# A change to a kernel

A Trainium2 kernel in Tile. Each change is traced through the code before it is run; then its result is given, and at the end why.

## The inputs

From the reference program:

~~~python
kernel_name = 'mk_gnn_ffn_d4_gnn_r16_ae2ca6'
~~~

The reference program's inputs, by name, type and shape:

~~~text
x: float32 [3125, 256]
src: int32 [100000]
dst: int32 [100000]
edge_attr_2: float32 [100000, 2]
edge_attr_3: float32 [100000, 3]
edge_weight: float32 [100000]
L0_gnn_W: float32 [256, 256]
L0_gnn_b: float32 [256]
L0_gnn_W1: float32 [256, 256]
L0_gnn_b1: float32 [256]
L0_gnn_W2: float32 [256, 256]
L0_gnn_b2: float32 [256]
L0_ffn_router_w: float32 [8, 256]
L0_ffn_w1: float32 [8, 256, 256]
L0_ffn_b1: float32 [8, 256]
L0_ffn_w2: float32 [8, 256, 256]
L0_ffn_b2: float32 [8, 256]
L1_gnn_W_forward: float32 [64, 256]
L1_gnn_W_reverse: float32 [64, 256]
L1_gnn_attn_forward: float32 [1, 4, 64]
L1_ffn_Wr: float32 [256, 8]
L1_ffn_br: float32 [8]
L1_ffn_ln_g: float32 [8, 256]
L1_ffn_ln_b: float32 [8, 256]
L1_ffn_W1: float32 [8, 256, 1024]
L1_ffn_b1: float32 [8, 1024]
L1_ffn_W2: float32 [8, 1024, 256]
L1_ffn_b2: float32 [8, 256]
L2_gnn_W: float32 [256, 256]
L2_gnn_a_src: float32 [8, 32]
L2_gnn_a_dst: float32 [8, 32]
L2_gnn_edge_W: float32 [256, 3]
L2_gnn_edge_b: float32 [256]
L2_gnn_bias: float32 [256]
L2_ffn_Wg: float32 [8, 256]
L2_ffn_bg: float32 [8]
L2_ffn_W1: float32 [8, 1024, 256]
L2_ffn_b1: float32 [8, 1024]
L2_ffn_W2: float32 [8, 256, 1024]
L2_ffn_b2: float32 [8, 256]
L3_gnn_W: float32 [3, 256, 256]
L3_gnn_b: float32 [3, 256]
L3_ffn_gate_w: float32 [256, 8]
L3_ffn_gate_b: float32 [8]
L3_ffn_w1: float32 [8, 256, 1024]
L3_ffn_b1: float32 [8, 1024]
L3_ffn_w2: float32 [8, 1024, 256]
L3_ffn_b2: float32 [8, 256]
~~~

## The kernel

This version passes the check below. Parts that the changes do not touch are left out, as marked.

~~~python
import math
from contextlib import ExitStack, contextmanager
import concourse.bass as bass
import concourse.tile as tile
from concourse import mybir
from concourse._compat import with_exitstack
from concourse.bass import ds
from concourse import bass_isa
F32 = mybir.dt.float32
BF16 = mybir.dt.bfloat16
F32R = mybir.dt.float32r
I32 = mybir.dt.int32
AF = mybir.ActivationFunctionType
OP = mybir.AluOpType
AX = mybir.AxisListType
PE = mybir.EngineType.PE
SP = mybir.EngineType.SP
DVE = mybir.EngineType.DVE
ACT = mybir.EngineType.Activation
PSUM = bass.MemoryType.PSUM
DRAM = bass.MemoryType.DRAM
P = 128
N = 3125
NT = 25
LAST = N - (NT - 1) * P
D = 256
NE = 8
E = 100000
EP = 125
EC = 800
TP = 80
TC = E // TP
CH = 4
G = CH * P
NU = (E + NT * (G - 1)) // G
NCK = NU * CH
# ... lines 37 to 42 left out
NKB = (E // P + NBLK + NT * (CH - 1)) // CH * CH
# ... lines 44 to 49 left out
ER = 100
# ... lines 51 to 56 left out
GT = 256
# ... lines 58 to 64 left out
class Net:
    def __init__(self, ctx, tc, a, out):
        self.ctx, self.tc, self.nc, self.a, self.out = ctx, tc, tc.nc, a, out
        self.const = ctx.enter_context(tc.tile_pool(name="const", bufs=1))
        self.dram = ctx.enter_context(tc.tile_pool(name="dram", bufs=1, space=DRAM))
        self.small = ctx.enter_context(tc.tile_pool(name="small", bufs=2))
        self.n_loads = 0
    def constants(self):
        nc, const = self.nc, self.const
# ... lines 74 to 81 left out
        self.identb = const.tile([P, P], BF16, name="identb")
        nc.vector.tensor_copy(self.identb, self.ident)
        self.before = const.tile([P, P], F32, name="before")
        nc.vector.tensor_scalar(self.before, jmp, 0.0, None, op0=OP.is_gt)
# ... lines 86 to 107 left out
        nc.vector.tensor_scalar(out, in_, add, at_least, op0=OP.add, op1=OP.max)
        nc.scalar.activation(out, out, AF.Sqrt)
        nc.vector.reciprocal(out, out)
    def layernorm(self, src, dst, after=None):
# ... lines 112 to 117 left out
        for t0 in range(0, NT, 5):
            for t in range(t0, t0 + 5):
                st = self.small.tile([P, 6], F32, name="ln_st", bufs=4)
# ... lines 121 to 134 left out
    def transposed(self, src, dst, psum, n=NT):
# ... lines 136 to 147 left out
    def normal(self, prep, at, scale=None):
        nc, src = self.nc, self.x
# ... lines 150 to 152 left out
        def stats(t):
            if prep is not None:
                prep(t)
            st = self.small.tile([P, 6], F32, name="ln_st", bufs=4)
# ... lines 157 to 172 left out
        def row(t, out):
            nc.scalar.activation(out, src[:, t, :], AF.Identity, scale=rstd[:, t : t + 1],
                                 bias=far[:, t : t + 1])
        return [(at, stats), (at + 1, root), (at + 2, inverse)], at + 7, row, mv, rstd
    def front(self, pool, xn, psum, prep, each, first=None, then=()):
        nc = self.nc
        stages, at, norm, mv, rstd = self.normal(prep, 0 if first is None else 1)
        if first is not None:
            stages.append((0, first))
        rows, pts, xTs = {}, {}, {}
        def normed(t):
            rows[t] = pool.tile([P, D], F32, name="ln_x", bufs=3) if xn is None else xn[:, t, :]
            norm(t, rows[t])
        def turned(t):
            pts[t] = psum.tile([P, 2, P], F32, name="ps_tr", bufs=2)
            row = rows.pop(t)
            for k in range(2):
                nc.tensor.transpose(pts[t][:, k, :], row[:, k * P : (k + 1) * P], self.ident)
# ... lines 191 to 199 left out
    def split(self, pool, src, parts, name):
        nc = self.nc
        nc.vector.tensor_copy(parts[0], src)
        rest = pool.tile(list(src.shape), F32, name=name)
        nc.vector.tensor_tensor(rest, src, parts[0], op=OP.subtract)
        nc.vector.tensor_copy(parts[1], rest)
        nc.vector.tensor_tensor(rest, rest, parts[1], op=OP.subtract)
        nc.vector.tensor_copy(parts[2], rest)
    def one_hots(self, pool, name, out, of, n, bufs=2):
# ... lines 209 to 219 left out
    def in_order(self, *engines):
        traced = self.nc.cur_bb.bb.instructions
        before = traced[-1] if len(traced) else None
        yield
        start = next((i + 1 for i in reversed(range(len(traced))) if traced[i] is before), 0)
        last = {}
        for ins in list(traced[start:]):
            if ins.engine not in engines or isinstance(ins, mybir.InstTensorLoad):
                continue
            if ins.engine in last:
                self.tc.add_manual_dep(
                    ins, last[ins.engine].name,
                    mybir.DependencyInfo(mybir.DependencyClass.NoSync, mybir.DependencyReason.DATA),
                    reason="in the order written")
            last[ins.engine] = ins
    def load_regs(self, engine, of, u, n, after, most=NT - 1):
# ... lines 236 to 242 left out
    def load_reg(self, engine, u, after, of=None, most=NT - 1):
        return self.load_regs(engine, self.tid if of is None else of, u, 1, after, most)[0]
# ... lines 245 to 248 left out
    def sort_edges(self):
        nc, tc, a = self.nc, self.tc, self.a
        self.tables = self.dram.tile([2 * (E + G), 8], F32, name="sorted_d")
        with tc.tile_pool(name="sg", bufs=1) as keep:
            with tc.tile_pool(name="sd", bufs=1) as pool:
                self.x = self.const.tile([P, NT, D], F32, name="x")
                rows = [self.x.rearrange("p t d -> p (t d)")[:ER, i * EC // ER * EP : (i + 1) * EC // ER * EP]
                        .rearrange("p (r e) -> p r e", e=EP) for i in range(5)]
                self.rank_constants(pool)
                with tc.tile_pool(name="sl", bufs=1) as lp, \
                        tc.tile_pool(name="sd_ps", bufs=1, space=PSUM) as psum:
                    wrong = self.out_of_order(lp, psum, rows)
                self.blank_chunks(pool)
                v = nc.values_load(wrong[0:1, 0:1], min_val=0, max_val=E)
                with tc.If(v > 0):
                    self.table_of_edges(1)
                    self.sort_by_dst(self.tables[E + G :])
# ... lines 266 to 285 stand in the diff
        nc, tc, a = self.nc, self.tc, self.a
        table = self.tables[part * (E + G) : (part + 1) * (E + G)]
        def flat(name, w=1):
            return bass.AP(tensor=a[name].tensor, offset=a[name].offset, ap=[[TC * w, TP], [1, TC * w]])
        with tc.tile_pool(name="te", bufs=1) as pool:
            pay = pool.tile([TP, TC, 8], F32, name="pay_d")
            at = pool.tile([TP, TC, 3], F32, name="at")
            nc.sync.dma_start(out=at.rearrange("p c w -> p (c w)"), in_=flat("edge_attr_3", 3))
            nc.scalar.copy(pay[:, :, 0:3], at)
            at2 = pool.tile([TP, TC, 2], F32, name="at2")
            nc.sync.dma_start(out=at2.rearrange("p c w -> p (c w)"), in_=flat("edge_attr_2", 2))
            nc.scalar.copy(pay[:, :, 6:8], at2)
            for i, name in ((3, "edge_weight"), (4, "src"), (5, "dst")):
                k = pool.tile([TP, TC], F32 if i == 3 else I32, name=name)
                nc.sync.dma_start(out=k, in_=flat(name))
                nc.scalar.copy(pay[:, :, i], k)
            nc.sync.dma_start(out=table[:E].rearrange("(p c) w -> p c w", p=TP), in_=pay)
            pad = pool.tile([P, CH, 8], F32, name="pad")
            nc.vector.memset(pad, 0.0)
            nc.sync.dma_start(out=table[E:].rearrange("(p c) w -> p c w", p=P), in_=pad)
    def out_of_order(self, pool, psum, rows):
        nc, a = self.nc, self.a
        NR = EC // ER
# ... lines 309 to 313 left out
        d = a["dst"]
# ... lines 315 to 320 left out
        src = pool.tile([ER, NR, EP], I32, name="srcs")
        nc.sync.dma_start(out=src, in_=flat("src"))
        nc.scalar.dma_start(out=rows[2], in_=flat("edge_weight"))
        at = pool.tile([ER, NR, EP, 2], F32, name="rows_at")
# ... lines 325 to 331 left out
        wrong = self.const.tile([P, 1], I32, name="wrong")
        nc.vector.tensor_copy(wrong, ps)
        nc.scalar.copy(rows[0], key[:, :, :EP])
        nc.vector.tensor_copy(rows[1], src)
        for i in range(2):
            nc.gpsimd.tensor_copy(rows[3 + i], at[:, :, :, i])
        return wrong
    def rows_of_table(self, pool, table, rows):
        nc = self.nc
        NR = EC // ER
        with self.tc.tile_pool(name="rt", bufs=1) as pool:
            part = pool.tile([ER, NR, EP * 8], F32, name="rt_rows")
            nc.sync.dma_start(out=part, in_=table[:E].rearrange("(r q e) w -> q r (e w)", q=ER, e=EP))
            of = part.rearrange("q r (e w) -> q r e w", w=8)
            for i, k in enumerate((5, 4, 3, 6, 7)):
                nc.vector.tensor_copy(rows[i], of[:, :, :, k])
    def blank_chunks(self, pool):
        nc = self.nc
        self.chunks = self.dram.tile([P * NKB, 5], F32, name="chunks")
# ... lines 351 to 357 left out
    def sort_by_dst(self, table):
        nc, tc = self.nc, self.tc
        B = 16
        tabs = [table] + [self.dram.tile([E, 8], F32, name=f"radix{i}") for i in range(3)]
        with tc.tile_pool(name="rx", bufs=1) as pool, tc.tile_pool(name="rx_ps", bufs=1, space=PSUM) as psum:
            one = pool.tile([EP, EC], F32, name="rx_one")
            nc.vector.memset(one, 1.0)
            for i in range(3):
                pay = pool.tile([EP, EC, 8], F32, name="rx_pay")
                nc.sync.dma_start(out=pay, in_=tabs[i][:E].rearrange("(p c) w -> p c w", p=EP))
                ki = pool.tile([EP, EC], I32, name="rx_key")
                nc.vector.tensor_copy(ki, pay[:, :, 5])
                di = pool.tile([EP, EC], I32, name="rx_digit")
                nc.vector.tensor_scalar(di, ki, 4 * i, B - 1, op0=OP.arith_shift_right, op1=OP.bitwise_and)
                dg = pool.tile([EP, EC], F32, name="rx_df")
                nc.vector.tensor_copy(dg, di)
# ... lines 374 to 376 left out
                for b in range(B):
                    m = pool.tile([EP, EC], F32, name="rx_m", bufs=2)
                    nc.vector.tensor_scalar(m, dg, float(b), None, op0=OP.is_equal)
# ... lines 380 to 392 left out
                nc.vector.tensor_tensor(first, first, tot, op=OP.subtract)
                nc.vector.tensor_tensor(first[:EP], first[:EP], ps[:EP], op=OP.add)
                for b in range(B):
                    m = pool.tile([EP, EC], F32, name="rx_m", bufs=2)
                    nc.vector.tensor_scalar(m, dg, float(b), first[:EP, b : b + 1], op0=OP.is_equal, op1=OP.mult)
                    nc.vector.tensor_tensor(rank, rank, m, op=OP.add)
                row = pool.tile([EP, EC], I32, name="rx_row")
                nc.vector.tensor_copy(row, rank)
                to = tabs[i + 1]
                for c in range(EC):
                    sc = nc.gpsimd.indirect_dma_start(
                        out=to, out_offset=bass.IndirectOffsetOnAxis(ap=row[:, c : c + 1], axis=0),
                        in_=pay[:, c, :], in_offset=None)
# ... lines 406 to 412 stand in the diff
        ps = psum.tile([P, NT], F32, name="ps_tot")
        nc.tensor.matmul(ps, self.ones[:NT], dn, start=True, stop=True)
        n = pool.tile([P, NT], F32, name="gd_n")
        nc.vector.tensor_copy(n, ps)
        gi = pool.tile([P, NT], I32, name="groups_i")
        nc.vector.tensor_scalar(gi, ps, float(G - 1), None, op0=OP.add)
        gj = pool.tile([P, NT], I32, name="groups_j")
        nc.vector.tensor_scalar(gj, gi, G.bit_length() - 1, None, op0=OP.arith_shift_right)
        groups = pool.tile([P, NT], F32, name="groups")
        nc.vector.tensor_scalar(groups, gj, 1.0, None, op0=OP.max)
        start = pool.tile([P, NT], F32, name="start")
        nc.vector.tensor_tensor_scan(start, self.ones[:, :NT], groups, 0.0, OP.mult, OP.add)
        self.n_groups = const.tile([1, 1], I32, name="n_groups")
        nc.vector.tensor_copy(self.n_groups, start[0:1, NT - 1 :])
        nc.vector.tensor_tensor(start, start, groups, op=OP.subtract)
        short = pool.tile([P, NT], F32, name="gd_short")
        nc.vector.scalar_tensor_tensor(short, groups, -float(G), n, op0=OP.mult, op1=OP.add)
        iu = self.ki[:, :NU]
        tf = pool.tile([P, NU], F32, name="gd_tf")
        nc.vector.memset(tf, 0.0)
        es = pool.tile([P, NU], F32, name="gd_es")
        nc.vector.tensor_scalar(es, iu, float(G), None, op0=OP.mult)
        end = pool.tile([P, NU], F32, name="gd_end")
        nc.vector.tensor_copy(end, n[:, 0:1].to_broadcast([P, NU]))
        for b in range(1, NT):
            at = pool.tile([P, NU], F32, name="gd_at", bufs=2)
            nc.vector.tensor_scalar(at, iu, start[:, b : b + 1], None, op0=OP.is_ge)
            nc.vector.tensor_tensor(tf, tf, at, op=OP.add)
            nc.vector.scalar_tensor_tensor(es, at, short[:, b - 1 : b], es, op0=OP.mult, op1=OP.add)
            nc.vector.scalar_tensor_tensor(end, at, n[:, b : b + 1], end, op0=OP.mult, op1=OP.add)
        nc.vector.tensor_scalar(es, es, float(E), None, op0=OP.min)
        self.tid_d = const.tile([1, NU], I32, name="tid_d")
        nc.vector.tensor_copy(self.tid_d, tf[0:1])
        self.goes_d = const.tile([P, NU + 1], F32, name="goes_d")
        nc.vector.memset(self.goes_d, 0.0)
        nc.vector.tensor_tensor(self.goes_d[:, 1:NU], tf[:, 1:], tf[:, : NU - 1], op=OP.is_equal)
        over = pool.tile([1, NU], F32, name="gd_over")
# ... lines 450 to 452 left out
        self.to_d = const.tile([1, NU], I32, name="to_d")
        nc.vector.tensor_tensor(self.to_d, over, tf[0:1], op=OP.add)
        other = pool.tile([1, 1], F32, name="gd_other")
# ... lines 456 to 480 stand in the diff
        j = pool.tile([P, CH], F32, name="gd_j")
        nc.vector.tensor_scalar(j, self.pidx.to_broadcast([P, CH]), float(CH), None, op0=OP.mult)
        nc.vector.tensor_tensor(j, j, self.iota[:, :CH], op=OP.add)
        nc.vector.tensor_tensor(rawg[:, :, :, 3], j[:, None, :].to_broadcast([P, NU, CH]),
                                end[:, :, None].to_broadcast([P, NU, CH]), op=OP.is_lt)
        code = pool.tile([P, NU, CH], F32, name="gd_code")
        iub = iu1[:, :, None].to_broadcast([P, NU, CH])
        nc.vector.tensor_tensor(code, rawg[:, :, :, 5], iub, op=OP.add)
        nc.vector.tensor_tensor(code, code, rawg[:, :, :, 3], op=OP.mult)
        nc.vector.tensor_tensor(code, code, iub, op=OP.subtract)
        self.codes = self.dram.tile([NUP * G + 2], F32, name="codes")
        more = (NUP - NU) * CH
        ends = pool.tile([P, more], F32, name="gd_ends")
        nc.vector.memset(ends, -1e6)
        nc.sync.dma_start(out=self.codes[0:1].rearrange("(a b) -> a b", a=1), in_=ends[0:1, 0:1])
        nc.sync.dma_start(out=self.codes[NU * G + 1 : NUP * G + 1].rearrange("(p b) -> p b", p=P), in_=ends)
        nc.sync.dma_start(out=self.codes[NUP * G + 1 :].rearrange("(a b) -> a b", a=1), in_=ends[0:1, 0:1])
        nc.sync.dma_start(out=self.codes[1 : NU * G + 1].rearrange("(u p c) -> p u c", p=P, c=CH), in_=code)
        di = pool.tile([P, NCK], I32, name="tb_ri")
        nc.vector.tensor_copy(di, raw[:, :, 5])
        dj = pool.tile([P, NCK], I32, name="tb_i")
        nc.vector.tensor_scalar(dj, di, P - 1, None, op0=OP.bitwise_and)
        lo = const.tile([P, NCK], F32, name="lo_d")
        nc.vector.tensor_copy(lo, dj)
        nc.vector.scalar_tensor_tensor(lo, lo, 1.0, raw[:, :, 3], op0=OP.add, op1=OP.mult)
        nc.vector.tensor_scalar(lo, lo, 1.0, None, op0=OP.subtract)
        self.lo_d = lo
    def edge_rows(self, pool):
        nc = self.nc
        self.lo_rows = self.dram.tile([NCK, P], BF16, name="lo_rows")
        lo_b = pool.tile([P, NCK], BF16, name="er_lo")
        nc.vector.tensor_copy(lo_b, self.lo_d)
        self.att_rows = self.dram.tile([NCK * 9, P], BF16, name="att_rows")
        parts = pool.tile([P, NU, 9, CH], BF16, name="er_parts")
        att = self.raw_g[:, :, 0:3].rearrange("p (u c) a -> p u a c", c=CH)
        self.split(pool, att, [parts[:, :, 3 * i : 3 * i + 3, :] for i in range(3)], "tb_cnt")
        pf = parts.rearrange("p u r c -> p (u r c)")
        self.er_all = self.dram.tile([P, NCK * 10], BF16, name="er_all")
        nc.sync.dma_start(out=self.er_all[:, :NCK], in_=lo_b)
        nc.sync.dma_start(out=self.er_all[:, NCK:], in_=pf)
    def penalties(self, pool):
        nc = self.nc
        NH = NUP // 2
        self.pens = self.dram.tile([NUP * 2, LP], F32, name="pens")
        co = pool.tile([NH, 2, G + 2], F32, name="pn_co")
        for i in range(2):
            nc.sync.dma_start(out=co[:, i], in_=bass.AP(
                tensor=self.codes.tensor, offset=self.codes.offset + i * NH * G, ap=[[G, NH], [1, G + 2]]))
        pen = pool.tile([NH, 2, 2, LP], F32, name="pn_pen")
        nc.vector.memset(pen, 0.0)
        for s in range(2):
            c = co[:, :, s * GH : s * GH + GH + 2]
            nc.vector.tensor_tensor(pen[:, :, s, : GH + 1], c[:, :, : GH + 1], c[:, :, 1:], op=OP.is_equal)
            nc.vector.tensor_tensor(pen[:, :, s, GH + 1 : GH + 3], c[:, :, 0:2], c[:, :, GH:], op=OP.is_equal)
        nc.vector.tensor_scalar(pen, pen, 1.0, BIG, op0=OP.subtract, op1=OP.mult)
        for i in range(2):
            for j in range(2):
                for q in range(4):
                    at = self.pens.offset + (i * NH * 2 + 4 * q + 2 * j) * LP
                    nc.sync.dma_start(
                        out=bass.AP(tensor=self.pens.tensor, offset=at, ap=[[2 * SB * LP, NH // SB], [1, 2 * LP]]),
# ... lines 542 to 558 stand in the diff
        nc = self.nc
        NS = len(UPTO)
        R = 3 * 32
# ... lines 562 to 571 left out
        for r in range(3):
            nc.vector.tensor_copy(df[:, r, :NT], self.ident[:, :NT])
            nc.vector.tensor_tensor(df[:, r, 1:NT], df[:, r, 1:NT], self.ident[:, : NT - 1], op=OP.subtract)
# ... lines 575 to 577 left out
        nc.vector.tensor_scalar(q5, self.iota[:EP, :NT], float(J5), self.pidx[:EP], op0=OP.mult, op1=OP.subtract)
# ... lines 579 to 586 left out
        same = pool.tile([EP, J5], F32, name="rk_same")
# ... lines 588 to 607 left out
        edges = pool.tile([NT, NS], F32, name="rk_edges")
        for i, u in enumerate(UPTO):
            nc.vector.memset(edges[:, i : i + 1], float(EP * u))
        half = pool.tile([P, NT], F32, name="rk_half")
        nc.vector.tensor_scalar(half, self.iota[:, :NT], -1.0, 0.5, op0=OP.mult, op1=OP.add)
        self.rank_const = rep, dif, same, halfg, halfn, byte, beforeb, c125, edges, half, zb
    def ranks(self, keep, rows):
        nc, tc, const = self.nc, self.tc, self.const
        NS = len(UPTO)
        R = 3 * 32
        J5 = 5
        rep, dif, same, halfg, halfn, byte, beforeb, c125, edges, half, zb = self.rank_const
# ... lines 620 to 622 left out
        row = keep.tile([EP, EC], I32, name="tb_row")
        self.pay, self.row, self.hi, self.lo = pay, row, hi, lo
        self.ki = keep.tile([P, NKB], F32, name="bk_k")
        nc.gpsimd.iota(self.ki, pattern=[[1, NKB]], base=0, channel_multiplier=0,
                       allow_small_or_imprecise_dtypes=True)
        with ExitStack() as st:
            mp = st.enter_context(tc.tile_pool(name="rk", bufs=1))
# ... lines 630 to 633 left out
            with tc.tile_pool(name="rk_tp", bufs=2, space=PSUM) as psum:
                H = EC // 2
                for i in (0, 1):
                    for h in range(2):
                        pt = psum.tile([EP, H], F32, name="rk_pt")
                        for q in range(4):
                            nc.tensor.transpose(pt[:, q * ER : (q + 1) * ER], rows[i][:, 4 * h + q, :],
                                                self.ident[:ER, :ER])
                        nc.vector.tensor_copy(ints[i][:, h * H : (h + 1) * H], pt)
# ... lines 643 to 647 left out
            psum = st.enter_context(tc.tile_pool(name="rk_ps", bufs=1, space=PSUM))
            sp = tc.tile_pool(name="rs", bufs=1)
# ... lines 650 to 657 left out
            if True:
# ... lines 659 to 679 left out
                mp = st.enter_context(tc.tile_pool(name="re", bufs=1))
                pn = psum.tile([NT, 2, NT], F32, name="rk_n")
# ... lines 682 to 746 left out
                last = mp.tile([NT, 1], F32, name="rk_last")
# ... lines 748 to 793 left out
                for i in (2, 3, 4):
                    for h in range(2):
                        pt = psum.tile([EP, H], F32, name="rk_pf", bufs=2)
# ... lines 797 to 817 left out
    def degrees(self, pool, psum):
# ... lines 819 to 837 left out
        for c0 in range(0, EC, JB):
# ... lines 839 to 855 left out
        pt = pool.tile([P, 2 * NT], F32, name="deg_sums")
# ... lines 857 to 877 left out
    def places_of_blocks(self, pool, psum, goes_on, to_i):
# ... lines 879 to 886 left out
        ki = self.ki
# ... lines 888 to 891 left out
        for h in range(4):
# ... lines 893 to 903 left out
            end = pool.tile([P, N2], F32, name="bk_end", bufs=2)
# ... lines 905 to 912 left out
        self.tiles = self.dram.tile([1, NKB + NKB // CH], I32, name="tiles")
# ... lines 914 to 919 left out
    def blocks(self):
        nc, tc = self.nc, self.tc
        SP = mybir.EngineType.SP
        self.mats = self.dram.tile([NBLK + 1, P, 2, P], F32, name="mats")
        with tc.tile_pool(name="bk", bufs=1) as pool, ExitStack() as st, \
# ... lines 925 to 929 left out
            with tc.tile_pool(name="bt", bufs=1) as tp:
# ... lines 931 to 934 left out
            last = []
            NS = len(UPTO)
# ... lines 937 to 948 left out
            def build(parts, between):
# ... lines 950 to 983 left out
                def products(k):
                    c0 = k % 4
# ... lines 986 to 994 left out
                def sums(k, ps):
                    for i in range(2):
# ... lines 997 to 1000 left out
                        if (k + i) % 4 == 0:
                            regs[:] = self.load_regs(SP, to_i, k, 4, last[-8] if len(last) >= 8 else None, NBLK)
# ... lines 1003 to 1007 left out
                        last.append(o)
# ... lines 1009 to 1016 left out
                with self.in_order(PE, DVE, ACT, SP):
# ... lines 1018 to 1042 left out
            with ExitStack() as more:
                for k0, k1 in TAILS:
                    more.enter_context(tc.If(n > k0))
                    build([(k0, k1)], lambda i: None)
    def first_layer(self, xp, psum):
        nc, a = self.nc, self.a
        self.xw = self.dram.tile([P, NT, D], F32, name="xw")
        w = xp.tile([P, 2, D], F32, name="w", bufs=1)
        nc.scalar.dma_start(out=w, in_=a["L0_gnn_W"].rearrange("(k p) f -> p k f", p=P))
        norm = self.layernorm(self.x, None, self.ranked)
        for t in range(NT):
            xn = xp.tile([P, D], F32, name="xn")
            norm(t, xn)
            ps = psum.tile([P, 2, P], F32, name="ps_tr")
            for k in range(2):
                nc.tensor.transpose(ps[:, k, :], xn[:, k * P : (k + 1) * P], self.ident)
            xT = xp.tile([P, 2, P], F32, name="xT")
            self.copy(t, xT, ps)
            py = psum.tile([P, D], F32, name="ps_y")
            for k in range(2):
                nc.tensor.matmul(py, xT[:, k, :], w[:, k, :], start=k == 0, stop=k == 1)
            y = xp.tile([P, D], F32, name="y0")
            self.copy(t + 1, y, py)
            nc.scalar.dma_start(out=self.xw[:, t, :], in_=y)
    def gcn_inputs(self):
        nc, tc, a = self.nc, self.tc, self.a
        self.l0 = ExitStack()
        loads = []
        if True:
            keep = self.l0.enter_context(tc.tile_pool(name="l0", bufs=1, side="right"))
# ... lines 1073 to 1082 left out
                     nc.vector.tensor_tensor(self.x, self.x, b2[:, None, :].to_broadcast([P, NT, D]), op=OP.add)]
            self.first_inputs = w1, bc, y
            self.before_build = {SP: loads, DVE: ready}
# ... lines 1086 to 1091 stand in the diff
            w2 = gp.tile([P, 2, D], F32, name="w2")
# ... lines 1093 to 1099 stand in the diff
                    of = self.mats[:NBLK].rearrange("(i j) p m n -> j m p i n", j=NT)[t, 1]
                    for i in range(0, NT, NT if t else 5):
                        i1 = i + (NT if t else 5)
                        (nc.scalar if i == 5 or i == 15 else nc.sync).dma_start(out=m[:, i:i1], in_=of[:, i:i1])
# ... lines 1104 to 1113 stand in the diff
                    ps = psum.tile([P, 2, P], F32, name="ps_tr")
                    for k in range(2):
                        nc.tensor.transpose(ps[:, k, :], acc[:, k * P : (k + 1) * P], self.ident)
                        nc.vector.tensor_scalar(hT[:, k, t * P : (t + 1) * P], ps[:, k, :],
                                                bc[:, 0, k : k + 1], None, op0=OP.add)
                for n0 in range(0, NT * P, 512):
                    n1 = min(n0 + 512, NT * P)
                    for f in range(2):
                        ps = psum.tile([P, 512], F32, name="ps_h")
# ... lines 1123 to 1127 left out
            self.l0.close()
            outs = st.enter_context(tc.tile_pool(name="l0ops", bufs=2, space=PSUM))
# ... lines 1130 to 1158 left out
    def softmax8(self, pool, lg):
# ... lines 1160 to 1163 left out
        nc.vector.tensor_tensor(p, lg, m[:, :, None].to_broadcast([P, NT, NE]), op=OP.subtract)
# ... lines 1165 to 1182 left out
    def top2(self, pool, p):
        nc = self.nc
        m1, oh1, _ = self.top(pool, p, "t1")
        p2 = pool.tile([P, NT, NE], F32, name="t_rest")
        nc.vector.scalar_tensor_tensor(p2, oh1, -3e38, p, op0=OP.mult, op1=OP.add)
        m2, oh2, _ = self.top(pool, p2, "t2")
# ... lines 1189 to 1200 left out
    def pair_of_scores(self, pool, lg):
        nc = self.nc
        m1, oh1, m2, oh2 = self.top2(pool, lg)
        nc.vector.tensor_tensor(m2, m2, m1, op=OP.subtract)
# ... lines 1205 to 1209 left out
    def slots(self, pool, keep, psum, oh1, oh2, numbers):
# ... lines 1211 to 1218 left out
        pn = psum.tile([P, NT, NE], F32, name="ps_n", bufs=1)
# ... lines 1220 to 1235 left out
        row = pool.tile([P, NT, NE], F32, name="sl_row")
# ... lines 1237 to 1240 left out
        slot = pool.tile([P, 2, NT], F32, name="sl_s")
# ... lines 1242 to 1267 left out
        tiles = pool.tile([P, P], BF16, name="sl_tiles")
        self.nc.scalar.copy(tiles, self.iota)
        return values, tiles
    def members(self, pool, keep, psum, slot, n, numbers):
        nc = self.nc
        k = slot.shape[1]
        values, tiles = numbers
        J = n * GT // P
# ... lines 1276 to 1284 left out
        pt = psum.tile([P, 3, J], F32, name="ps_tok", bufs=1)
# ... lines 1286 to 1311 left out
    def experts(self, eid, tok, to, xrows, ybuf, pre, b, F, act, usual, scale_shift=None, gated=False,
                between=None):
        nc, a = self.nc, self.a
        SP = mybir.EngineType.SP
        FP = F // P
        per = 1 if gated else 2
        with ExitStack() as st:
            tc = self.tc
            wp = st.enter_context(tc.tile_pool(name="ew", bufs=3))
            hp = st.enter_context(tc.tile_pool(name="eh", bufs=2))
# ... lines 1322 to 1324 left out
            last = []
            def group(u):
# ... lines 1327 to 1338 left out
                    h = wp.tile([P, 2], F32, name="es")
                    last[-1] = nc.sync.dma_start(
                        out=h, in_=scale_shift[1][:, ds(r, 1), :].rearrange("p o k -> p (o k)"))
                xb = hp.tile([P, GJ, D + gated], F32, name="xb", bufs=3)
                for j in range(GJ):
                    self.gather(xb[:, j, :], xrows, tok[:, GJ * u + j : GJ * u + j + 1])
                xe = hp.tile([P, 2, GT], F32, name="xe")
                for k in range(2):
                    pt = psum.tile([P, GT], F32, name="ps_tr")
                    for j in range(GJ):
                        nc.tensor.transpose(pt[:, j * P : (j + 1) * P], xb[:, j, k * P : (k + 1) * P], self.ident)
                    if scale_shift is None:
                        self.copy(k, xe[:, k, :], pt)
                    else:
                        nc.vector.tensor_scalar(xe[:, k, :], pt, g[:, k : k + 1], h[:, k : k + 1],
                                                op0=OP.mult, op1=OP.add)
                hT = hp.tile([P, FP, GT], F32, name="hT")
                for f in range(FP):
                    ps = psum.tile([P, GT], F32, name="ps_h", bufs=3)
# ... lines 1358 to 1361 left out
                yb = hp.tile([P, GJ, D], F32, name="yb", bufs=3)
                for j in range(GJ):
# ... lines 1364 to 1368 left out
                    if gated:
                        nc.vector.tensor_scalar(yb[:, j, :], yb[:, j, :], xb[:, j, D:], None, op0=OP.mult)
                        self.finite(hp, yb[:, j, :])
                for j in range(GJ):
# ... lines 1373 to 1376 left out
                    tc.declare_no_dep(sc.ins, group=f"outputs{pre}", reason="rows of other tokens")
# ... lines 1378 to 1383 left out
            with ExitStack() as more:
                for u0, u1 in zip(usual, usual[1:]):
                    more.enter_context(tc.If(n > u0))
                    last.clear()
                    for u in range(u0, u1):
                        group(u)
    def expert_buffers(self, pool):
        nc = self.nc
        zero = pool.tile([P, D], F32, name="slot_zero")
        nc.vector.memset(zero, 0.0)
        self.xrows = [self.dram.tile([NT * P, D], F32, name=f"xrows{i}") for i in range(3)]
        self.ybuf = [self.dram.tile([2 * NT * P, D], F32, name=f"ybuf{i}") for i in range(3)]
        self.xgated = self.dram.tile([NT * P, D + 1], F32, name="xgated")
        self.ygated = self.dram.tile([NT * P, D], F32, name="ygated")
        for t in range(0, NT, 5):
            nc.scalar.dma_start(out=self.ygated.rearrange("(t p) d -> p t d", p=P)[:, t : t + 5, :],
                                in_=zero[:, None, :].to_broadcast([P, 5, D]))
        for yb in self.ybuf:
            for i in range(2):
                nc.scalar.dma_start(out=yb[((i + 1) * NT - 1) * P + LAST : (i + 1) * NT * P],
                                    in_=zero[: P - LAST])
    def routed(self, layer, prep, first=None):
        nc, tc, a = self.nc, self.tc, self.a
        st = ExitStack()
        xp = st.enter_context(tc.tile_pool(name="ex", bufs=1, side="right"))
        with tc.tile_pool(name="exn", bufs=1) as np_, \
                tc.tile_pool(name="exps", bufs=2, space=PSUM) as psum:
            xn = (np_ if layer else xp).tile([P, NT, D], F32, name="xn")
# ... lines 1412 to 1416 left out
            m1, oh1, m2, oh2 = (self.pair_of_scores if layer == 2 else self.pair_of_probs)(xp, lg)
# ... lines 1418 to 1427 left out
            tok, to, eid = self.slots(np_, xp, psum, oh1, oh2, numbers)
        self.chosen = st, xn, m1, m2, tok, to, eid
    def moe(self, layer, then):
        nc, tc, a = self.nc, self.tc, self.a
# ... lines 1432 to 1442 stand in the diff
        else:
            self.experts(eid, tok, to, xrows, ybuf, "L2_ffn_W", "L2_ffn_b", 1024, AF.Relu, USUAL_NG)
        yp = st.enter_context(tc.tile_pool(name="ey", bufs=3, side="right"))
        of = ybuf.rearrange("(i t p) d -> p i t d", i=2, p=P)
# ... lines 1447 to 1456 left out
        then(prep, st)
    def attention(self, prep, before):
# ... lines 1459 to 1462 left out
        stash = self.dram.tile([NKB // CH, P, CH * TW], F32, name="stash")
        rows = self.dram.tile([NKB, P], BF16, name="src_rows")
        QS = 4
        with ExitStack() as st:
            keep = st.enter_context(tc.tile_pool(name="l1", bufs=1))
# ... lines 1468 to 1473 left out
            with tc.tile_pool(name="l1x", bufs=1) as xp, \
                    tc.tile_pool(name="l1t", bufs=4) as tp, \
                    tc.tile_pool(name="l1xps", bufs=2, space=PSUM) as psum:
                ch = xp.tile([P, NKB, 5], F32, name="ch")
                nc.sync.dma_start(out=ch, in_=self.chunks.rearrange("(p c) w -> p c w", p=P))
                for k0 in range(0, NKB, P):
                    n = min(P, NKB - k0)
                    pt = psum.tile([P, P], F32, name="ps_r")
                    nc.tensor.transpose(pt[:n], ch[:, k0 : k0 + n, 0], self.ident)
                    row = tp.tile([P, P], BF16, name="row")
                    nc.scalar.copy(row[:n], pt[:n])
                    nc.scalar.dma_start(out=rows[k0 : k0 + n], in_=row[:n])
                nc.scalar.copy(lo, ch[:, :, 1])
                nc.scalar.copy(ab, ch[:, :, 3:5])
                w = xp.tile([P, 2, 2 * TW], F32, name="w")
# ... lines 1489 to 1491 left out
                at = xp.tile([O, H], F32, name="at")
                nc.sync.dma_start(out=at, in_=a["L1_gnn_attn_T"])
                for i, name in enumerate(("L1_gnn_W_forward", "L1_gnn_W_reverse")):
                    wr = xp.tile([O, D], F32, name="wr", bufs=2)
# ... lines 1496 to 1509 left out
                self.front(xp, None, psum, prep, each, then=(kept,))
            before.close()
            late = st.enter_context(tc.tile_pool(name="l1e", bufs=1))
# ... lines 1513 to 1517 left out
            def settle(k0, k1, i):
                e = ex[:, k0:k1, :]
                nc.vector.scalar_tensor_tensor(e, e, 0.2, e, op0=OP.mult, op1=OP.max)
                no = late.tile([P, NKB - USUAL_NKB], F32, name="none")
# ... lines 1522 to 1528 stand in the diff
                    for i, (k0, k1) in parts.items():
                        done[k1 // CH - 1] = (k0, k1, i)
                    ohs, gs, regs, last = {}, {}, {}, {}
                    for q in range(q0, q1 + 2):
                        if q < q1:
                            lb = gp.tile([P, G], BF16, name="lb")
                            nc.sync.dma_start(out=lb, in_=row_bcast(rows, G, q * G))
                            oh = mp.tile([P, G], F32, name="ot")
                            nc.vector.tensor_scalar(oh, lb, self.pidx, None, op0=OP.is_equal)
                            ohs[q] = oh
                            regs[q] = self.load_regs(PE, src_tile, q * CH, CH, last.get(q - 3))
                        if q0 <= q - 1 < q1:
                            oh = ohs.pop(q - 1)
                            ps = psum.tile([P, CH, 256], F32, name="ps_g")
                            for c, r in enumerate(regs.pop(q - 1)):
                                last[q - 1] = nc.tensor.matmul(
# ... lines 1545 to 1547 left out
                        if q0 <= q - 2 < q1:
# ... lines 1549 to 1553 left out
                                                    op=OP.mult)
                            m = mp.tile([P, CH, TW], F32, name="m")
                            nc.gpsimd.tensor_tensor(m, f[:, :, 0, :], f[:, :, 1, :], op=OP.add)
                            nc.scalar.copy(ex[:, k : k + CH, :], m[:, :, O:])
# ... lines 1558 to 1563 stand in the diff
                with tc.If(n > USUAL_NKB):
                    messages(USUAL_NKB // CH, NKB // CH, {QS: (USUAL_NKB, NKB)})
            best = self.small.tile([P, H], F32, name="l1_best")
            most = self.small.tile([P, H], F32, name="l1_most")
# ... lines 1568 to 1573 left out
            flat = acc.rearrange("p t d -> p (t d)")
            with tc.tile_pool(name="l1s", bufs=4) as sp, tc.tile_pool(name="l1w", bufs=1) as wp, \
                    tc.tile_pool(name="l1ps", bufs=4, space=PSUM) as psum:
# ... lines 1577 to 1586 stand in the diff
                            oh = sp.tile([P, CH, P], F32, name="oh")
                            if q % 3 == 2:
                                ab1 = sp.tile([P, CH, P], F32, name="oh_abs", bufs=2)
# ... lines 1590 to 1607 left out
                        if q0 <= q - 2 < q1:
                            r = self.load_reg(DVE, q - 2, adds[-4] if len(adds) >= 4 else None, dst_tile)
                            sl = flat[:, ds(r * AW, AW)]
                            adds.append(nc.vector.tensor_tensor(sl, sl, pss.pop(q - 2), op=OP.add))
# ... lines 1612 to 1617 stand in the diff
                    sums(USUAL_NKB // CH, NKB // CH)
            rec = self.small.tile([P, NT, H], F32, name="l1_rec")
            nc.vector.tensor_scalar(rec, acc[:, :, H * O : H * O + H], 1e-10, None, op0=OP.add)
            nc.vector.reciprocal(rec, rec)
            self.in_norm = self.const.tile([P, NT], F32, name="in_norm")
# ... lines 1623 to 1628 left out
    def gat_constants(self, pool, psum):
        nc = self.nc
        H, R = 8, P
# ... lines 1632 to 1650 left out
        of = pool.tile([P, 1], F32, name="c_of")
        nc.vector.scalar_tensor_tensor(of, group, 2.0, bits[1], op0=OP.mult, op1=OP.add)
# ... lines 1653 to 1660 left out
        nc.vector.tensor_tensor(self.halves[:, 0, :], self.halves[:, 0, :], self.halves[:, 1, :], op=OP.subtract)
# ... lines 1662 to 1671 left out
        pt = psum.tile([H, R], F32, name="c_pt")
        nc.tensor.transpose(pt, self.of_head, self.ident[:R, :R])
        self.to_rows = pool.tile([H, R], F32, name="c_to_rows")
        nc.vector.tensor_copy(self.to_rows, pt)
    def gat(self, prep, before):
# ... lines 1677 to 1681 left out
        R = P
        SP = mybir.EngineType.SP
        self.tid = self.tid_d
        idx, lo = self.idx_d, self.lo_d
        table = self.dram.tile([NT * P, TW], F32, name="table2")
        rows = self.dram.tile([NT * P, 2, D], F32, name="rows2")
        kept = self.dram.tile([P, NT, D], F32, name="kept")
        with ExitStack() as st:
            keep = st.enter_context(tc.tile_pool(name="l2", bufs=1))
# ... lines 1691 to 1705 left out
            with tc.tile_pool(name="l2x", bufs=1) as xp, \
                    tc.tile_pool(name="l2t", bufs=3) as tp, \
                    tc.tile_pool(name="l2xps", bufs=2, space=PSUM) as psum:
# ... lines 1709 to 1740 left out
            with tc.tile_pool(name="l2g", bufs=1) as gp, tc.tile_pool(name="l2i", bufs=3) as ip, \
# ... lines 1742 to 1783 left out
                    at = ip.tile([27, G], BF16, name="at")
# ... lines 1785 to 1798 left out
                def encode(k):
                    at = ins[k][2]
                    ersk[k] = []
                    for h in range(2):
                        er = op.tile([P, G], F32, name="er", bufs=4)
# ... lines 1804 to 1890 left out
                def back(b):
                    al, pen, _ = part[b]
# ... lines 1893 to 1945 left out
                        same = bp.tile([H, 1], F32, name="same")
# ... lines 1947 to 2084 left out
    def hops(self, prep, before):
        nc, tc, a = self.nc, self.tc, self.a
        with ExitStack() as st:
            keep = st.enter_context(tc.tile_pool(name="l3h", bufs=1))
# ... lines 2089 to 2093 left out
            stages, at, norm, _, _ = self.normal(prep, 0, self.out_norm)
            rows = {}
            def row(t):
                rows[t] = keep.tile([P, D], F32, name="hn", bufs=4)
# ... lines 2098 to 2109 left out
    def hops_with(self, parts, w, b, of):
        nc, tc = self.nc, self.tc
        with ExitStack() as st:
            keep = st.enter_context(tc.tile_pool(name="l3", bufs=1))
            gp = st.enter_context(tc.tile_pool(name="l3g", bufs=3))
            op = st.enter_context(tc.tile_pool(name="l3o", bufs=3))
            psum = st.enter_context(tc.tile_pool(name="l3ps", bufs=2, space=PSUM))
            def rows():
# ... lines 2118 to 2133 left out
            for i in range(3):
# ... lines 2135 to 2160 left out
                def turned(t):
                    acc = state[t]
                    pt = psum.tile([P, 2, P], F32, name="ps_tr")
# ... lines 2164 to 2192 left out
    def switch(self):
        nc, tc, a = self.nc, self.tc, self.a
        with ExitStack() as st:
            xp = st.enter_context(tc.tile_pool(name="s", bufs=1))
            self.finite_constants(xp)
            with tc.tile_pool(name="sx", bufs=1) as np_, \
# ... lines 2199 to 2205 left out
                prb, oh, _ = self.top(np_, p, "t1")
# ... lines 2207 to 2215 left out
                pn = psum.tile([P, NT, NE], F32, name="ps_n", bufs=1)
# ... lines 2217 to 2243 left out
                of = np_.tile([P, NT, NE], F32, name="of")
# ... lines 2245 to 2307 left out
    same = ["L0_gnn_W", "L0_gnn_W1", "L0_gnn_W2", "L0_gnn_b2", "L0_ffn_w1", "L0_ffn_w2", "L0_ffn_b2",
            "L1_gnn_W_forward", "L1_gnn_W_reverse", "L1_ffn_Wr", "L1_ffn_br", "L1_ffn_W1", "L1_ffn_W2",
            "L1_ffn_b2", "L2_gnn_edge_b", "L2_gnn_bias", "L2_ffn_bg", "L2_ffn_b2", "L3_gnn_W", "L3_gnn_b",
            "L3_ffn_gate_w", "L3_ffn_gate_b", "L3_ffn_w1", "L3_ffn_w2", "L3_ffn_b2", "L2_gnn_a_src",
            "L2_gnn_a_dst"]
# ... lines 2313 to 2343 left out
~~~

## The check

Each version is built for the chip and then run in the instruction-level simulator with its race detector on. The run must end, and the outputs must be finite and agree with the reference within bounds. A version can fail by a data race, a semaphore race, a deadlock, NaN or inf, wrong values, a read of memory that it has not written, or a refusal by the build. The simulator fills memory that was never written with NaN and refuses most reads of bytes that still belong to an earlier tile. Tile gives a tile its slot at its first write; tiles of one tag take their slots in the order in which the code first writes them, while other ready work may be reordered; a deadlock over slots is found when the kernel is built. The race detector takes semaphore waits and drains, with what follows from them, as order. Queue order serves between TensorE's matmuls and transposes, except in the row-tile case below; on another engine it does not order a compute instruction's write after an earlier compute instruction's read, whatever the distance. It also counts as data races, when nothing orders them, two engines on one PSUM bank and 32-partition quadrant, reads included; two matmuls from different row tiles of one tiling mode into one bank and quadrant; and two Pool instructions in which different Q7 cores both read or both write the same 16 partitions, the cores being counted from each operand's start partition. A wait on an engine's compute instruction covers its earlier compute instructions. Most reads of SBUF or PSUM bytes last written under another tensor's name are refused, padding included.

## Change 1, to the kernel above

~~~diff
--- before.py
+++ after.py
@@ -266,20 +266,16 @@
                     self.rows_of_table(pool, self.tables[E + G :], rows)
                 self.ranks(keep, rows)
             self.load_x()
-            with tc.tile_pool(name="sr", bufs=1) as early:
-                with tc.tile_pool(name="st", bufs=1) as gpool, \
-                        tc.tile_pool(name="st_ps", bufs=1, space=PSUM) as psum, \
-                        tc.tile_pool(name="l0x", bufs=2) as xp, tc.tile_pool(name="l0xps", bufs=2, space=PSUM) as xpsum:
-                    starts = self.groups_of_dst(early, gpool, psum, wrong)
-                    self.first_layer(xp, xpsum)
-                    self.table_of_edges(0)
-                    self.load_groups(early, starts)
-                with tc.tile_pool(name="dg", bufs=1) as pool, \
-                        tc.tile_pool(name="dg_ps", bufs=1, space=PSUM) as psum:
-                    self.expert_buffers(pool)
-                    self.degrees(pool, psum)
-                    self.codes_of_groups(pool)
-                    self.edge_rows(pool)
+            with tc.tile_pool(name="st", bufs=1) as gpool, \
+                    tc.tile_pool(name="st_ps", bufs=1, space=PSUM) as psum, \
+                    tc.tile_pool(name="l0x", bufs=2) as xp, tc.tile_pool(name="l0xps", bufs=2, space=PSUM) as xpsum:
+                self.groups_of_dst(gpool, psum, wrong)
+                self.first_layer(xp, xpsum)
+                self.table_of_edges(0)
+            with tc.tile_pool(name="dg", bufs=1) as pool, \
+                    tc.tile_pool(name="dg_ps", bufs=1, space=PSUM) as psum:
+                self.expert_buffers(pool)
+                self.degrees(pool, psum)
             self.gcn_inputs()
             self.blocks()
     def table_of_edges(self, part):
@@ -406,7 +402,7 @@
                     tc.declare_no_dep(sc.ins, group=f"radix{i}", reason="rows of other edges")
                     tc.add_to_no_dep_group(f"radix{i}", sc.ins)
         nc.sync.dma_start(out=table[:E], in_=tabs[3])
-    def groups_of_dst(self, early, pool, psum, wrong):
+    def groups_of_dst(self, pool, psum, wrong):
         nc, const = self.nc, self.const
         dn = pool.tile([NT, NT], F32, name="gd_dn")
         nc.vector.tensor_scalar(dn, self.ident[:NT, :NT], self.sizes, None, op0=OP.mult)
@@ -456,25 +452,28 @@
         nc.vector.tensor_scalar(other, wrong[0:1], 0.0, float(E + G), op0=OP.is_gt, op1=OP.mult)
         es_i = const.tile([1, NU], I32, name="es_d")
         nc.vector.tensor_scalar(es_i, es[0:1], other, None, op0=OP.add)
-        left = early.tile([P, NU], F32, name="gd_left")
-        nc.vector.tensor_tensor(left, end, es, op=OP.subtract)
-        iu1 = early.tile([P, NU], F32, name="gd_iu1")
-        nc.vector.tensor_scalar(iu1, iu, 1.0, None, op0=OP.add)
-        self.left, self.iu1 = left, iu1
-        return es_i
-    def load_groups(self, early, es_i):
+        left = pool.tile([P, 2, NU], F32, name="gd_left")
+        nc.vector.tensor_tensor(left[:, 0], end, es, op=OP.subtract)
+        nc.vector.tensor_scalar(left[:, 1], iu, 1.0, None, op0=OP.add)
+        self.left = self.dram.tile([P, 2, NU], F32, name="left_d")
+        nc.sync.dma_start(out=self.left, in_=left)
+        self.starts = es_i
+    def load_groups(self, pool):
         nc = self.nc
         SP = mybir.EngineType.SP
-        raw = early.tile([P, NCK, 8], F32, name="raw_d")
-        rawg = raw.rearrange("p (u c) w -> p u c w", c=CH)
+        self.raw_g = pool.tile([P, NCK, 8], F32, name="raw_d")
+        rawg = self.raw_g.rearrange("p (u c) w -> p u c w", c=CH)
         last = []
         for u in range(NU):
-            r = self.load_reg(SP, u, last[u - 8] if u >= 8 else None, es_i, 2 * E + G)
+            r = self.load_reg(SP, u, last[u - 8] if u >= 8 else None, self.starts, 2 * E + G)
             last.append(nc.sync.dma_start(
                 out=rawg[:, u], in_=self.tables[ds(r, G), :].rearrange("(p c) w -> p c w", c=CH)))
-        self.raw_g = raw
+            yield
     def codes_of_groups(self, pool):
-        nc, const, raw, end, iu1 = self.nc, self.const, self.raw_g, self.left, self.iu1
+        nc, const, raw = self.nc, self.const, self.raw_g
+        left = pool.tile([P, 2, NU], F32, name="gd_left")
+        nc.sync.dma_start(out=left, in_=self.left)
+        end, iu1 = left[:, 0], left[:, 1]
         rawg = raw.rearrange("p (u c) w -> p u c w", c=CH)
         self.idx_d = const.tile([P, NCK], I32, name="idx_d")
         nc.vector.tensor_copy(self.idx_d, raw[:, :, 4])
@@ -542,17 +541,17 @@
                         in_=pen[4 * j + q :: SB, i].rearrange("u s w -> u (s w)"))
     def rows_of_edges(self, pool, psum):
         nc = self.nc
-        er = pool.tile([P, NCK * 10], BF16, name="er")
-        nc.scalar.dma_start(out=er, in_=self.er_all)
         i = 0
-        for src, dst, n in ((er[:, :NCK], self.lo_rows, NCK), (er[:, NCK:], self.att_rows, NCK * 9)):
+        for src, dst, n in ((self.er_all[:, :NCK], self.lo_rows, NCK), (self.er_all[:, NCK:], self.att_rows, NCK * 9)):
             for c0 in range(0, n, P):
                 m = min(P, n - c0)
-                pt = psum.tile([P, P], BF16, name="ps_h")
-                nc.tensor.transpose(pt[:m], src[:, c0 : c0 + m], self.identb)
+                er = pool.tile([P, P], BF16, name="er", bufs=4)
+                nc.sync.dma_start(out=er[:, :m], in_=src[:, c0 : c0 + m])
+                pt = psum.tile([P, P], BF16, name="ps_h", bufs=2)
+                nc.tensor.transpose(pt[:m], er[:, :m], self.identb)
                 row = pool.tile([P, P], BF16, name="er_row", bufs=4)
                 self.copy(i, row[:m], pt[:m])
-                nc.scalar.dma_start(out=dst[c0 : c0 + m], in_=row[:m])
+                nc.sync.dma_start(out=dst[c0 : c0 + m], in_=row[:m])
                 i += 1
                 yield
     def rank_constants(self, pool):
@@ -1086,6 +1085,8 @@
     def gcn(self):
         nc, tc, a = self.nc, self.tc, self.a
         w1, bc, y = self.first_inputs
+        self.edges = ExitStack()
+        groups = self.load_groups(self.edges.enter_context(tc.tile_pool(name="sr", bufs=1)))
         with ExitStack() as st:
             gp = st.enter_context(tc.tile_pool(name="l0g", bufs=1))
             gT = gp.tile([P, 2, NT * P], F32, name="hT")
@@ -1093,7 +1094,6 @@
             nc.scalar.dma_start(out=w2, in_=a["L0_gnn_W2"].rearrange("(k p) f -> p k f", p=P))
             with tc.tile_pool(name="l0h", bufs=1) as hp, \
                     tc.tile_pool(name="l0hps", bufs=2, space=PSUM) as psum:
-                rows = self.rows_of_edges(hp, psum)
                 hT = hp.tile([P, 2, NT * P], F32, name="h7T")
                 for t in range(NT):
                     m = hp.tile([P, NT, P], F32, name="m", bufs=3)
@@ -1104,10 +1104,8 @@
                     pa = psum.tile([P, D], F32, name="ps_a")
                     for i in range(NT):
                         nc.tensor.matmul(pa, m[:, i, :], y[:, i, :], start=i == 0, stop=i == NT - 1)
-                    for _ in range(3):
-                        next(rows, None)
-                    if t == 2:
-                        self.penalties(hp)
+                    for _ in range(NU // NT + 1):
+                        next(groups, None)
                     acc = hp.tile([P, D], F32, name="acc", bufs=2)
                     nc.vector.tensor_tensor(acc, pa, y[:, t, :], op=OP.add)
                     nc.vector.tensor_scalar(acc, acc, self.dinv[:, t : t + 1], None, op0=OP.mult)
@@ -1432,11 +1430,17 @@
         st, xn, m1, m2, tok, to, eid = self.chosen
         xrows, ybuf = self.xrows[layer], self.ybuf[layer]
         if layer == 0:
+            cp = self.edges.enter_context(tc.tile_pool(name="cg", bufs=1))
             def between(u):
+                if u == 1:
+                    self.codes_of_groups(cp)
+                if u == 3:
+                    self.edge_rows(cp)
                 if u < 5:
                     part = self.x[:, 5 * u : 5 * u + 5, :]
                     nc.vector.tensor_tensor(part, part, xn[:, 5 * u : 5 * u + 5, :], op=OP.add)
             self.experts(eid, tok, to, xrows, ybuf, "L0_ffn_w", "L0_ffn_b", 256, AF.Gelu, USUAL_NG, between=between)
+            self.edges.close()
         elif layer == 1:
             self.experts(eid, tok, to, xrows, ybuf, "L1_ffn_W", "L1_ffn_b", 1024, AF.Gelu, USUAL_NG,
                          (a["L1_ffn_ln_g"], a["L1_ffn_ln_b"]))
@@ -1522,7 +1526,8 @@
                 nc.vector.tensor_scalar(no[:, : k1 - k0], lo[:, k0:k1], 0.0, -BIG, op0=OP.is_lt, op1=OP.mult)
                 nc.vector.tensor_tensor(e, e, no[:, : k1 - k0, None].to_broadcast([P, k1 - k0, H]), op=OP.add)
                 nc.vector.tensor_reduce(top[:, i, :], e.rearrange("p c h -> p h c"), AX.X, OP.max)
-            with tc.tile_pool(name="l1g", bufs=6) as gp, tc.tile_pool(name="l1m", bufs=4) as mp, \
+            with tc.tile_pool(name="pn", bufs=1) as pp, \
+                    tc.tile_pool(name="l1g", bufs=6) as gp, tc.tile_pool(name="l1m", bufs=4) as mp, \
                     tc.tile_pool(name="l1gps", bufs=4, space=PSUM) as psum:
                 def messages(q0, q1, parts):
                     done = {}
@@ -1558,6 +1563,7 @@
                             nc.sync.dma_start(out=stash[q - 2], in_=m)
                             if q - 2 in done:
                                 settle(*done[q - 2])
+                self.penalties(pp)
                 part = USUAL_NKB // QS
                 messages(0, USUAL_NKB // CH, {i: (i * part, (i + 1) * part) for i in range(QS)})
                 n = nc.values_load(self.n_chunks_i[0:1, 0:1], min_val=0, max_val=NKB)
@@ -1577,10 +1583,13 @@
                 rhss = [wp.tile([P, CH, AW], F32, name=f"rhs{i}") for i in range(4)]
                 for t in rhss:
                     nc.gpsimd.memset(t[:, :, AW - 1 :], 1.0)
+                rows = self.rows_of_edges(sp, psum)
                 def sums(q0, q1):
                     adds, pss = [], {}
                     for q in range(q0, q1 + 2):
                         k = q * CH
+                        if q % 3 == 0:
+                            next(rows, None)
                         if q < q1:
                             m = sp.tile([P, CH, TW], F32, name="ms", bufs=6)
                             nc.sync.dma_start(out=m, in_=stash[q])
@@ -1612,6 +1621,8 @@
                 exps(0, 64)
                 exps(64, USUAL_NKB)
                 sums(0, USUAL_NKB // CH)
+                for _ in rows:
+                    pass
                 n = nc.values_load(self.n_chunks_i[0:1, 0:1], min_val=0, max_val=NKB)
                 with tc.If(n > USUAL_NKB):
                     exps(USUAL_NKB, NKB)
~~~

### Trace

1. The hunks in order.
- `sort_edges`: pool `sr` goes. `load_groups`, `codes_of_groups` and `edge_rows` leave this phase.
- `groups_of_dst`: `left` becomes a [P, 2, NU] tile of pool `st` and is copied to the DRAM tile `left_d`. `es_i` is kept as `self.starts`.
- `load_groups`: becomes a generator that yields once per u, with `raw_d` in the pool it is given.
- `codes_of_groups`: reloads `left` from DRAM.
- `rows_of_edges`: each chunk is loaded from `er_all` into tag `er` (bufs 4). Tag `ps_h` has bufs 2, and DMAs move to SP.
- `gcn`: opens `self.edges` with pool `sr` and pulls the groups. `penalties` and `rows` are gone from it.
- `moe(0)`: pool `cg`; codes at u == 1, edge rows at u == 3, then `edges.close()`.
- `attention`: pool `pn` with `penalties`, then `rows_of_edges(sp, psum)` inside `sums`.

2. Are all groups loaded? G = 4·128 = 512. NU = (100000 + 25·511)//512 = 112775//512 = 220, and NCK = 880. `range(NU // NT + 1)` is 9 calls per t, 225 calls in 25 trips. t = 0 issues u = 0..8, t = 12 issues u = 108..116, and t = 24 issues 216..219 and then ends the generator, the rest returning None. All 220 slices `rawg[:, u]` are written, so `raw_g` is complete before moe(0). The attribute `self.raw_g` is set at the first `next`, before its readers.

3. Is the register rule kept across yields? `last[u - 8] if u >= 8` uses a list local to the generator, so u = 8 refers to DMA 0 and u = 219 to DMA 211. The gcn t loop shows no `tc.If`, so printed code keeps these in one block. The body of `load_regs` is left out; its arguments differ only in taking the starts from `self.starts`, the const tile `es_d` written in `groups_of_dst`. That tile is in `const`, so it outlives pool `st`.

4. What do the moved loads read? `self.tables[ds(r, G), :]` is filled by `table_of_edges(0)`, including the pad rows E..E+G, in `sort_edges`, or by the sorted second half when `wrong` > 0. Both precede gcn, and Tile tracks the DRAM tile by its accesses. The starts still get `float(E + G)` added when `wrong` is positive. No write to the tables follows.

5. Does `codes_of_groups` touch anything now dead? `self.ki` belongs to `keep` of pool `sg`, closed after `sort_edges`. The old `iu1` was derived from `ki`, which would be a dangling read if recomputed. The new code derives it while `ki` lives: `tensor_scalar(left[:, 1], iu, 1.0, ...)`, then stores it. The body otherwise reads `raw`, `self.pidx` and `self.iota`, which other late code also uses. `left[:, 0]` and `left[:, 1]` are both [P, NU], so `end[:, :, None]` and `iu1[:, :, None]` broadcast as before. Both halves of `left` are written before the store, and the reload covers the full tile.

6. Does any reader come before the moved writers? `codes`, `idx_d` and `lo_d` are now made in moe(0). `penalties` reads `codes` in `attention`, after it. `edge_rows` reads `lo_d` and `raw_g` at u == 3, after u == 1. `rows_of_edges` reads `er_all` later still. `gat` reads `self.idx_d, self.lo_d` and comes after `attention`. The call of `between` lies in lines left out; the existing x adds for u = 0..4 need it to be called for those five values, which include 1 and 3. No printed line of `blocks`, `degrees` or `experts` reads these names.

7. Is pool nesting sound? `sr` opens on the left before `l0g`, and `l0h` and `exn` close above it. `cg` opens in moe(0), the expert pools open and close inside `experts`, and then `self.edges.close()` pops `cg` and `sr`. The `ex` and `ey` pools are on the right side. `attention` starts only through `then(prep, st)`, after the close. The end of gcn is left out; printed structure gives a proper stack.

8. Is there space in gcn? `raw_d` is 880·8·4 = 28160 bytes. Gone from `l0h` are `er` 17600, `er_row` 1024, `pn_co` 2·514·4 = 4112, and `pn_pen` with 16·LP bytes, where LP must be at least GH + 3. With GH at 256 that is at least 4144, so 26880 in all and growth of about 1.3 KB. In moe(0), `cg` holds about 1760 + 3520·3 + 1760 + 15840 + 10560 plus small ones, near 41 KB. With `raw_d` 28 KB, x 25.6 KB, xn 25.6 KB and the F = 256 expert buffers this stays well under the usable 208 KiB.

9. Is there space in attention? `pn` adds about 8.3 KB beside `l1g` and `l1m`, and `er` plus `er_row` add 2 KB to `l1s`. The totals cannot be formed from printed lines.

10. PSUM: `ps_g` is [P, 4, 256] fp32, 4096 bytes or two banks, times 4 = all 8 banks. `penalties` takes no PSUM, so that holds. In `l1ps` the sums tag takes 4 banks if [P, AW] fits one bank, and `ps_h` takes 2, giving 6 of 8. Its tile call is left out; the printed `exps` calls show no PSUM use.

11. Run `rows_of_edges`. For lo, 880 columns make 7 chunks, the last with m = 880 − 768 = 112. For att, 7920 columns make 62 chunks, the last m = 112. `er[:, :m]` is written and exactly `er[:, :m]` is transposed, so no stale tail is read. The output `pt[:m]` is BF16 with BF16 input, 128 contiguous elements, an even run: whole 4-byte words as the Trainium skill's PSUM page requires for a 2-byte transpose. `row[:m]` goes to `dst[c0 : c0 + m]`. All 69 chunks cover both destinations.

12. Is the generator drained safely around the If? `next(rows, None)` at q % 3 == 0 runs inside the first `sums`, and `for _ in rows: pass` finishes it before `tc.If(n > USUAL_NKB)`. The second `sums` then gets None, so no rows instruction lands in the conditional block. Every `pt` is copied out in the same step, so a 2-slot ring cannot wait on a later writer. Likewise `er` and `er_row` each finish within their own step.

13. Could two engines meet on one PSUM bank? `ps_h` is its own tag, and live tiles do not share a bank. The transpose writes, one engine copies, and Tile puts the wait between them. The transpose clears has_written bits of its own bank only, so the open accumulation in the sums tag is unharmed.

14. `penalties` bounds: the last read is i = 1, row NH − 1, ending at NUP·G + 2, the size of `codes`. Every one of its elements is written by the four DMAs in `codes_of_groups`. `pens` is consumed only in `gat`.

15. Weighing: no fault is found. The riskiest new access is the late use of `end` and `iu1` after `ki` is gone, closed by `nc.sync.dma_start(out=left, in_=self.left)` from data stored while `ki` lived. Remaining risk is SBUF or PSUM space in `attention`, which cannot be summed. The forecast is a pass.

Verdict before the run: it passes the check (chance of passing: 80 in 100).

### Result

The version passed the check.

## Why change 1 passed

A near version deadlocked:

~~~text
DeadlockException: Deadlock detected!
Tile ps_h_44566 (needed by I-44567, InstMatmult from kernel.py::1122) is waiting for a slot of tag 'ps_h' (without tag= or offset=, a tile's tag is its name) of pool 'l0hps' (bufs=2); all of that tag's slots are held by ps_h_44558, ps_h_44562.
If the tiles on a line above must be live at the same time, raise bufs= for their tag or give some of them another tag.
  line 2351, in kernel: with _tile.TileContext(nc) as tc:
~~~

From that version to this one:

~~~diff
--- before.py
+++ after.py
@@ -453,7 +453,8 @@
         es_i = const.tile([1, NU], I32, name="es_d")
         nc.vector.tensor_scalar(es_i, es[0:1], other, None, op0=OP.add)
-        left = pool.tile([P, NU], F32, name="gd_left")
-        nc.vector.tensor_tensor(left, end, es, op=OP.subtract)
-        self.left = self.dram.tile([P, NU], F32, name="left_d")
+        left = pool.tile([P, 2, NU], F32, name="gd_left")
+        nc.vector.tensor_tensor(left[:, 0], end, es, op=OP.subtract)
+        nc.vector.tensor_scalar(left[:, 1], iu, 1.0, None, op0=OP.add)
+        self.left = self.dram.tile([P, 2, NU], F32, name="left_d")
         nc.sync.dma_start(out=self.left, in_=left)
         self.starts = es_i
@@ -471,8 +472,7 @@
     def codes_of_groups(self, pool):
         nc, const, raw = self.nc, self.const, self.raw_g
-        end = pool.tile([P, NU], F32, name="gd_left")
-        nc.sync.dma_start(out=end, in_=self.left)
-        iu1 = pool.tile([P, NU], F32, name="gd_iu1")
-        nc.vector.tensor_scalar(iu1, self.ki[:, :NU], 1.0, None, op0=OP.add)
+        left = pool.tile([P, 2, NU], F32, name="gd_left")
+        nc.sync.dma_start(out=left, in_=self.left)
+        end, iu1 = left[:, 0], left[:, 1]
         rawg = raw.rearrange("p (u c) w -> p u c w", c=CH)
         self.idx_d = const.tile([P, NCK], I32, name="idx_d")
~~~

The weak place is `iu1`. It is used in `codes_of_groups`, now called from `moe` under `if u == 1`, yet it comes from `self.ki`, a tile of pool `sg`, which closes when `sort_edges` ends. The passing version computes it while that pool is open, with `nc.vector.tensor_scalar(left[:, 1], iu, 1.0, None, op0=OP.add)`. It stores both halves in `left_d` and reloads them with `nc.sync.dma_start(out=left, in_=self.left)`. The DRAM pool stays open, so no late instruction names `ki`.

The near version had `nc.vector.tensor_scalar(iu1, self.ki[:, :NU], 1.0, None, op0=OP.add)` in `codes_of_groups`. Tile's release of a tile depends on all its accessors, so `ki` could not be freed before that late read, while the pools of `gcn` could be placed over its bytes. The message names only the end of the chain: `ps_h_44566` waits in pool `l0hps` for `ps_h_44558` and `ps_h_44562`. Likely their consumers write a tile laid over `ki`, and the late read stands behind them. The message does not name `ki`; the differing lines point to it. In the kernel before the change, `groups_of_dst` computed `iu1` from `ki` while `sg` was open, and `codes_of_groups` read only that result, also inside `sg`.

The trace in hindsight. The forecast was right. Step 5 decided it: it names `ki`, its pool and the early computation. Its conditional "would be a dangling read if recomputed" fits the hazard, but the near run shows the form it takes: a slot deadlock at build.

The counts hold: 220 groups, 225 calls, 69 chunks with last width 112, at most 1280 bytes of growth in `gcn` (with GH at 256; LP is not printed), 40480 bytes in `cg` before the small tiles.

Steps 3, 6, 7, 8, 9, 10 and 14 leaned on left-out lines. The pass settles the space in `attention`, the PSUM total, the calls of `between` for 1 and 3, and the pool order. Behaviour on a chip was not run.

To carry over. When a computation moves past the close of a Tile pool, list every tile it reads, including handles kept on `self`. Check that each is in a pool still open, or was copied out while its pool lived; a late read can hold back the release and deadlock the build at an unrelated tag.
